# A change to a kernel

A Trainium2 kernel in Tile. Each change is traced through the code before it is run; then its result is given, and at the end why.

## The reference

~~~python
import numpy as np
import jax
import jax.numpy as jnp
def _softmax(x, axis=-1):
    return jax.nn.softmax(x, axis=axis)
def _gelu(x):
    return jax.nn.gelu(x, approximate=True)
def _silu(x):
    return jax.nn.silu(x)
def _sigmoid(x):
    return jax.nn.sigmoid(x)
def _layernorm(x, axis=-1, eps=1e-05):
    m = jnp.mean(x, axis=axis, keepdims=True)
    v = jnp.var(x, axis=axis, keepdims=True)
    return (x - m) / jnp.sqrt(v + eps)
def _scatter_add(tgt, idx, src, axis=0):
    return tgt.at[idx].add(src)
def _segment_sum(src, seg, n):
    return jax.ops.segment_sum(src, seg, n)
kernel_name = 'mk_cond_resid_d1_seqx_r4_d36b50'
def setup_inputs(seed: int=0):
    np.random.seed(seed)
    _w = jnp.asarray
    def _rec_inputs():
        import jax
        import jax.numpy as jnp
        _rk = jax.random.key(seed)
        x = -0.0005207 + 1.001 * jax.random.normal(jax.random.fold_in(_rk, 1), (8, 512, 256), jnp.float32)
        _lenS = 512 - jax.random.randint(jax.random.fold_in(_rk, 7), (8,), 0, max(1, 512 // 4) + 1, jnp.int32)
        _lenS2 = 512 - jax.random.randint(jax.random.fold_in(_rk, 8), (8,), 0, max(1, 512 // 4) + 1, jnp.int32)
        fside_Bx8_0 = jax.random.uniform(jax.random.fold_in(_rk, 11), (8, 8), jnp.float32, 0.0, 0.556406)
        condB_sharedgateprob = jax.random.uniform(jax.random.fold_in(_rk, 12), (8,), jnp.float32, 0.0, 0.794948)
        return (x, fside_Bx8_0, condB_sharedgateprob)
    x, fside_Bx8_0, condB_sharedgateprob = _rec_inputs()
    def _L0_cond_setup():
        import jax, jax.numpy as jnp
        import numpy as np
        E, B, S, D, F = (8, 2, 256, 256, 1024)
        key = jax.random.key(seed)
        ks = jax.random.split(key, 9)
        sc_d = 1.0 / np.sqrt(D)
        sc_f = 1.0 / np.sqrt(F)
        hidden_states = jax.random.normal(ks[0], (B, S, D), dtype=jnp.float32)
        gating_probs = jax.nn.softmax(jax.random.normal(ks[1], (B, E), dtype=jnp.float32), axis=-1)
        shared_gate_prob = jax.nn.sigmoid(jax.random.normal(ks[2], (B, 1), dtype=jnp.float32))
        Wg = jax.random.normal(ks[3], (E, D, F), dtype=jnp.float32) * sc_d
        Wu = jax.random.normal(ks[4], (E, D, F), dtype=jnp.float32) * sc_d
        Wd = jax.random.normal(ks[5], (E, F, D), dtype=jnp.float32) * sc_f
        Sg = jax.random.normal(ks[6], (D, F), dtype=jnp.float32) * sc_d
        Su = jax.random.normal(ks[7], (D, F), dtype=jnp.float32) * sc_d
        Sd = jax.random.normal(ks[8], (F, D), dtype=jnp.float32) * sc_f
        return {'hidden_states': hidden_states, 'gating_probs': gating_probs, 'shared_gate_prob': shared_gate_prob, 'Wg': Wg, 'Wu': Wu, 'Wd': Wd, 'Sg': Sg, 'Su': Su, 'Sd': Sd}
    _L0_cond_all = _L0_cond_setup()
    _L0_cond_in = {k: v for k, v in _L0_cond_all.items() if k in ('Wg', 'Wu', 'Wd', 'Sg', 'Su', 'Sd')}
    del _L0_cond_all
    return {'x': x, 'fside_Bx8_0': fside_Bx8_0, 'condB_sharedgateprob': condB_sharedgateprob, 'L0_cond_Wg': _L0_cond_in['Wg'], 'L0_cond_Wu': _L0_cond_in['Wu'], 'L0_cond_Wd': _L0_cond_in['Wd'], 'L0_cond_Sg': _L0_cond_in['Sg'], 'L0_cond_Su': _L0_cond_in['Su'], 'L0_cond_Sd': _L0_cond_in['Sd']}
def reference(x, fside_Bx8_0, condB_sharedgateprob, L0_cond_Wg, L0_cond_Wu, L0_cond_Wd, L0_cond_Sg, L0_cond_Su, L0_cond_Sd):
    import jax
    import jax.numpy as jnp
    def _L0_cond_ref(hidden_states, gating_probs, shared_gate_prob, Wg, Wu, Wd, Sg, Su, Sd):
        import jax, jax.numpy as jnp
        import numpy as np
        E, B, S, D, F = (8, 2, 256, 256, 1024)
        h = hidden_states
        g = jnp.einsum('bsd,edf->ebsf', h, Wg)
        u = jnp.einsum('bsd,edf->ebsf', h, Wu)
        expert_outs = jnp.einsum('ebsf,efd->ebsd', jax.nn.silu(g) * u, Wd)
        expert_output = jnp.einsum('be,ebsd->bsd', gating_probs, expert_outs)
        shared = jnp.einsum('bsf,fd->bsd', jax.nn.silu(h @ Sg) * (h @ Su), Sd)
        sg = shared_gate_prob[:, :, None]
        return (1.0 - sg) * expert_output + sg * shared
    x = x + _L0_cond_ref(x, fside_Bx8_0, condB_sharedgateprob[:, None], L0_cond_Wg, L0_cond_Wu, L0_cond_Wd, L0_cond_Sg, L0_cond_Su, L0_cond_Sd)
    return x
~~~

## The kernel

This version passes the check below.

~~~python
from contextlib import ExitStack
import concourse.bass as bass
import concourse.tile as tile
from concourse import mybir
from concourse.bass import ts
from concourse.masks import make_identity
from concourse._compat import with_exitstack
F32 = mybir.dt.float32
AF = mybir.ActivationFunctionType
ALU = mybir.AluOpType
PSUM = bass.MemoryType.PSUM
@with_exitstack
def kernel_body(
    ctx: ExitStack,
    tc: tile.TileContext,
    x: bass.AP,
    gates: bass.AP,
    shared_gate: bass.AP,
    Wg: bass.AP,
    Wu: bass.AP,
    Wd: bass.AP,
    Sg: bass.AP,
    Su: bass.AP,
    Sd: bass.AP,
    out: bass.AP,
):
    nc = tc.nc
    B, S, D = x.shape
    E, _, F = Wg.shape
    P = 128
    NT = S // P
    NE = E + 1
    NI = 4
    GRP = F // (NI * P)
    NH = B // NI
    CI = (0.0, 1.0, -1.0, 2.0)
    PAIRS = ((1, 0), (0, 2), (3, 0), (1, 2), (3, 1), (3, 2))
    OWN = (0, 1, 2, 3, 4, 5)
    const = ctx.enter_context(tc.tile_pool(name="const", bufs=1))
    wpool = ctx.enter_context(tc.tile_pool(name="w", bufs=5))
    atpool = ctx.enter_context(tc.tile_pool(name="at", bufs=3))
    upool = ctx.enter_context(tc.tile_pool(name="u", bufs=3))
    xpool = ctx.enter_context(tc.tile_pool(name="xp", bufs=4))
    vpool = ctx.enter_context(tc.tile_pool(name="v", bufs=3))
    bpool = ctx.enter_context(tc.tile_pool(name="b", bufs=2))
    ppool = ctx.enter_context(tc.tile_pool(name="p", bufs=6))
    ddpool = ctx.enter_context(tc.tile_pool(name="dd", bufs=8))
    hpool = ctx.enter_context(tc.tile_pool(name="h", bufs=11))
    sumpool = ctx.enter_context(tc.tile_pool(name="sum", bufs=8))
    tpool = ctx.enter_context(tc.tile_pool(name="t", bufs=2))
    apool = ctx.enter_context(tc.tile_pool(name="ap", bufs=1))
    zpool = ctx.enter_context(tc.tile_pool(name="z", bufs=6))
    spool = ctx.enter_context(tc.tile_pool(name="s", bufs=4))
    dpool = ctx.enter_context(tc.tile_pool(name="d", bufs=2))
    iopool = ctx.enter_context(tc.tile_pool(name="io", bufs=2))
    dram = ctx.enter_context(
        tc.tile_pool(name="dram", bufs=1, space=bass.MemoryType.DRAM)
    )
    ps_g = ctx.enter_context(tc.tile_pool(name="ps_g", bufs=3, space=PSUM))
    ps_o = ctx.enter_context(tc.tile_pool(name="ps_o", bufs=1, space=PSUM))
    ident = const.tile([P, P], F32, name="ident")
    make_identity(nc, ident)
    gp = nc.gpsimd
    ve = nc.vector
    def weights(e):
        return (Wg[e], Wu[e], Wd[e]) if e < E else (Sg, Su, Sd)
    coef = const.tile([P, NE, B], F32, name="coef")
    gt = const.tile([P, B, E], F32, name="gt")
    sgt = const.tile([P, B], F32, name="sgt")
    def load_gates():
        nc.scalar.dma_start(
            gt.rearrange("p b e -> p (b e)"),
            gates.rearrange("b e -> (b e)").partition_broadcast(P),
        )
        nc.scalar.dma_start(sgt, shared_gate.partition_broadcast(P))
    def make_coef():
        rest = const.tile([P, B], F32, name="rest")
        gp.tensor_scalar(rest, sgt, -1.0, 1.0, ALU.mult, ALU.add)
        for e in range(E):
            gp.tensor_tensor(coef[:, e, :], gt[:, :, e], rest, ALU.mult)
        gp.tensor_copy(coef[:, E, :], sgt)
    scratch = {}
    back = {}
    made = []
    xhub = {}
    turned = [False, False]
    po_next = [0]
    held = [False, False]
    def new_po(name, turns=False):
        k = po_next[0]
        if held[k]:
            k = 1 - k
        if not turns:
            po_next[0] = 1 - k
        return ps_o.tile([P, S], F32, tag=f"po{k}", name=name), k
    def turn(bank, blocks):
        for t, block in enumerate(blocks):
            nc.tensor.transpose(bank[:, ts(t, P)], block, ident)
    def load_rows(pool, tag, b):
        rows = []
        for c in range(2):
            t = pool.tile([P, 2, D], F32, tag=tag, name=f"xin{b}_{c}")
            nc.sync.dma_start(
                t, x[b].rearrange("(p t) d -> p t d", t=NT)[:, 2 * c : 2 * c + 2, :]
            )
            rows.append(t)
        return rows
    def turn_x(h, pool, tag, loaded=None):
        rows = loaded or [load_rows(pool, tag, NI * h)]
        for i in range(NI):
            xt = xpool.tile([P, 2, S], F32, tag="x", name=f"x{h}_{i}")
            for n_, k in enumerate((0, 1) if CI[i] == 0.0 else (1, 0)):
                pt, n = new_po(f"ptx{h}_{i}_{k}", h > 0)
                turn(pt, [rows[i][t // 2][:, t % 2, ts(k, P)] for t in range(NT)])
                turned[n] = True
                if k == 1:
                    nc.scalar.copy(xt[:, 1], pt)
                elif CI[i] == 0.0:
                    ve.tensor_copy(xt[:, 0], pt)
                else:
                    ve.scalar_tensor_tensor(
                        xt[:, 0], xt[:, 1], -CI[i], pt, ALU.mult, ALU.add
                    )
                if n_ == 1:
                    xhub[h, i] = xt
                    if len(rows) < NI:
                        rows.append(load_rows(pool, tag, NI * h + i + 1))
                yield
    def make_forms(h, p):
        i, j = PAIRS[p]
        d = CI[i] - CI[j]
        v, b0, b1 = (
            zpool.tile([P, S], F32, tag="z", name=f"f{k}{h}_{p}") for k in range(3)
        )
        ve.tensor_sub(v, xhub[h, i][:, 0], xhub[h, j][:, 0])
        if d != 1.0:
            ve.tensor_scalar(v, v, 1.0 / d, None, ALU.mult)
        ve.tensor_add(b0, v, xhub[h, j][:, 1])
        gp.tensor_tensor(b1, v, xhub[h, i][:, 1], ALU.add)
        made.append((h, p, (v, b0, b1)))
    def store_made():
        for h, p, tiles in made:
            scratch[h, p] = dram.tile([P, 3, S], F32, tag=f"xs{h}_{p}", name=f"xs{h}_{p}")
            for k, t in enumerate(tiles):
                nc.sync.dma_start(scratch[h, p][:, k], t)
        made.clear()
    def x_difference(u, p):
        i, j = PAIRS[p]
        v = vpool.tile([P, S], F32, tag="v", name=f"v{u.name}_{p}")
        if (u.h, p) not in scratch:
            d = CI[i] - CI[j]
            ve.tensor_sub(v, xhub[u.h, i][:, 0], xhub[u.h, j][:, 0])
            if d != 1.0:
                ve.tensor_scalar(v, v, 1.0 / d, None, ALU.mult)
        else:
            nc.sync.dma_start(v, scratch[u.h, p][:, 0])
        u.V[p] = v
    def x_sums(u, p):
        i, j = PAIRS[p]
        v = u.V[p]
        b = bpool.tile([P, 2, S], F32, tag="b", name=f"b{u.name}_{p}")
        if (u.h, p) not in scratch:
            ve.tensor_add(b[:, 0], v, xhub[u.h, j][:, 1])
            gp.tensor_tensor(b[:, 1], v, xhub[u.h, i][:, 1], ALU.add)
            scratch[u.h, p] = dram.tile(
                [P, 3, S], F32, tag=f"xs{u.h}_{p}", name=f"xs{u.h}_{p}"
            )
            u.store.append((scratch[u.h, p], v, b))
        else:
            nc.sync.dma_start(b, scratch[u.h, p][:, 1:3])
        u.VB[p] = b
    def store_forms(u):
        for to, v, b in u.store:
            nc.sync.dma_start(to[:, 0], v)
            nc.sync.dma_start(to[:, 1:3], b)
        u.store = []
    def touch_banks():
        banks = [
            pool.tile([P, S], F32, tag=tag, name=f"touch{tag}{k}")
            for pool, tag, n in ((ps_g, "g0", 3), (ps_g, "g1", 3), (ps_o, "po0", 1), (ps_o, "po1", 1))
            for k in range(n)
        ]
        zero = zpool.tile([P, 2 * S], mybir.dt.bfloat16, tag="z", name="zero")[:, :S]
        ve.memset(zero, 0.0)
        warm = const.tile([P, 1], F32, name="warm")
        nc.scalar.activation(warm, ident[:, 0:1], AF.Silu)
        for bank in banks:
            nc.tensor.matmul(bank, zero[:, 0:P], zero, start=True, stop=True)
    class Unit:
        pass
    units = []
    for h in range(NH):
        for e in range(NE):
            for g in range(GRP):
                u = Unit()
                u.n, u.h, u.e, u.g = len(units), h, e, g
                u.opens = e == 0 and g == 0
                u.closes = e == NE - 1 and g == GRP - 1
                u.name = f"{h}_{e}_{g}"
                u.raw, u.at, u.U, u.W, u.V, u.VB = {}, {}, {}, {}, {}, {}
                u.Ps, u.Ds, u.f, u.bank, u.h_ = {}, {}, {}, {}, {}
                u.sg, u.rows, u.cols, u.X, u.store = {}, {}, {}, {}, []
                u.sums = []
                u.ad, u.Ud, u.Wd = {}, {}, {}
                units.append(u)
    def load_w(u, i):
        t = wpool.tile([P, 2, 2, P], F32, tag="w", name=f"w{u.name}_{i}")
        for m in range(2):
            nc.sync.dma_start(
                t[:, m],
                weights(u.e)[m][:, ts(NI * u.g + i, P)].rearrange(
                    "(k p) f -> p k f", p=P
                ),
            )
        u.raw[i] = t
    def make_at(u, i):
        raw = u.raw[i]
        if CI[i] == 0.0:
            u.at[i] = raw[:, :, 1]
            return
        t = atpool.tile([P, 2, P], F32, tag="at", name=f"at{u.name}_{i}")
        at_of(t, CI[i], raw[:, :, 0], raw[:, :, 1])
        u.at[i] = t
    def at_of(t, c, a, A):
        if c == -1.0:
            gp.tensor_tensor(t, A, a, ALU.subtract)
        else:
            gp.tensor_tensor(t, a, A, ALU.add)
            if c == 2.0:
                gp.tensor_tensor(t, t, a, ALU.add)
    def w_difference(u, p):
        i, j = PAIRS[p]
        U = upool.tile([P, 2, P], F32, tag="u", name=f"u{u.name}_{p}")
        gp.tensor_tensor(U, u.at[i], u.at[j], ALU.subtract)
        u.U[p] = U
    def w_sums(u, p):
        i, j = PAIRS[p]
        d = CI[i] - CI[j]
        W = bpool.tile([P, 2, 2, P], F32, tag="wb", name=f"wb{u.name}_{p}")
        a = [u.raw[k][:, :, 0] for k in (i, j)]
        if d != 1.0:
            for r in range(2):
                nc.scalar.mul(W[:, r], a[r], d)
                a[r] = W[:, r]
        gp.tensor_tensor(W[:, 0], u.U[p], a[0], ALU.subtract)
        gp.tensor_tensor(W[:, 1], a[1], u.U[p], ALU.subtract)
        u.W[p] = W
    def load_d(u):
        t = dpool.tile([P, NI, D], F32, tag="wd", name=f"wd{u.name}")
        r0 = NI * u.g * P
        nc.sync.dma_start(
            t, weights(u.e)[2][r0 : r0 + NI * P].rearrange("(c p) d -> p c d", p=P)
        )
        u.raw_d = t
    def make_ad(u):
        a, A = u.raw_d[:, :, 0:P], u.raw_d[:, :, P : 2 * P]
        t = dpool.tile([P, NI - 1, P], F32, tag="ad", name=f"ad{u.name}")
        for i in range(NI):
            u.ad[i] = A[:, i]
            if CI[i] != 0.0:
                u.ad[i] = t[:, i - 1]
                at_of(u.ad[i], CI[i], a[:, i], A[:, i])
        u.a2 = dpool.tile([P, NI, P], F32, tag="a2", name=f"a2{u.name}", bufs=1)
        nc.scalar.mul(u.a2, a, 2.0)
    def d_forms(u, p):
        i, j = PAIRS[p]
        lo, hi = min(i, j), max(i, j)
        U = upool.tile([P, P], F32, tag="ud", name=f"ud{u.name}_{p}", bufs=6)
        gp.tensor_tensor(U, u.ad[i], u.ad[j], ALU.subtract)
        W = upool.tile([P, 2, P], F32, tag="wd", name=f"wd{u.name}_{p}", bufs=6)
        at, d = U.unsqueeze(1).to_broadcast([P, 2, P]), CI[i] - CI[j]
        for c, a in ((2.0, u.a2), (1.0, u.raw_d)):
            if d >= c:
                gp.tensor_tensor(W, at, a[:, lo : hi + 1 : hi - lo, 0:P], ALU.subtract)
                at, d = W, d - c
        u.Ud[p] = U
        u.Wd[p] = {lo: W[:, 0], hi: W[:, 1]}
    def new_bank(u, m, name):
        return ps_g.tile([P, S], F32, tag=f"g{m}", name=f"{name}{m}_{u.name}")
    def finish(u, m, i, j, bank):
        if m == 0:
            s = spool.tile([P, S], F32, tag="sg", name=f"sg{i}{j}_{u.name}")
            nc.scalar.activation(s, bank, AF.Silu)
            u.sg[i, j] = s
        else:
            b = NI * u.h + j
            t = hpool.tile([P, S], F32, tag="h", name=f"h{i}{j}_{u.name}")
            ve.scalar_tensor_tensor(
                t, u.sg[i, j], coef[:, u.e, b : b + 1], bank, ALU.mult, ALU.mult
            )
            u.h_[i, j] = t
    def P_step(u, i, m):
        bank = new_bank(u, m, f"c{i}{i}")
        u.bank[i, i, m] = bank
        nc.tensor.matmul(
            bank, u.raw[i][:, m, 0], xhub[u.h, i][:, 0], start=True, stop=True
        )
        if i < 3:
            t = ppool.tile([P, S], F32, tag="p", name=f"P{i}{m}_{u.name}")
            nc.scalar.copy(t, bank)
            u.Ps[i, m] = t
        for p, (k, j) in enumerate(PAIRS):
            if max(k, j) == i:
                o = u.Ps[min(k, j), m]
                t = o
                if i < 3:
                    t = zpool.tile([P, S], F32, tag="z", name=f"f{k}{j}{m}_{u.name}")
                if k == i:
                    ve.tensor_sub(t, o, bank)
                else:
                    ve.tensor_sub(t, bank, o)
                u.f[p, m] = t
    def Q_step(u, i, m):
        bank = u.bank[i, i, m]
        nc.tensor.matmul(
            bank, u.at[i][:, m], xhub[u.h, i][:, 1],
            start=False, stop=True, skip_group_check=True,
        )
        finish(u, m, i, i, bank)
        t = ddpool.tile([P, S], F32, tag="dd", name=f"D{i}{m}_{u.name}")
        nc.scalar.copy(t, bank)
        u.Ds[i, m] = t
    def seed(u, p):
        i, j = PAIRS[p]
        for m in range(2):
            u.bank[j, i, m] = new_bank(u, m, f"c{j}{i}")
            nc.scalar.copy(u.bank[j, i, m], u.f[p, m])
    def R1_step(u, p, m):
        i, j = PAIRS[p]
        bank = u.bank[j, i, m]
        nc.tensor.matmul(
            bank, u.U[p][:, m], u.V[p], start=False, stop=True, skip_group_check=True
        )
        other = new_bank(u, m, f"c{i}{j}")
        u.bank[i, j, m] = other
        ve.tensor_sub(other, u.Ds[j, m], bank)
    def R_step(u, p, m, r):
        i, j = PAIRS[p] if r == 0 else PAIRS[p][::-1]
        bank = u.bank[i, j, m]
        nc.tensor.matmul(
            bank, u.W[p][:, r, m], u.VB[p][:, r],
            start=False, stop=True, skip_group_check=True,
        )
        if r == 1:
            ve.tensor_add(bank, bank, u.Ds[j, m])
        finish(u, m, i, j, bank)
    def h_sums(u, p):
        i, j = PAIRS[p]
        u.X[p] = tpool.tile([P, S], F32, tag="t", name=f"X{p}_{u.name}")
        ve.tensor_sub(u.X[p], u.h_[j, i], u.h_[i, j])
        for k, l in ((i, j), (j, i)):
            for which, n in (("rows", k), ("cols", l)):
                u.sums.append((which, n, (k, l)))
    def add_sum(u):
        which, n, at = u.sums.pop(0)
        sums = getattr(u, which)
        first = n not in sums
        if first:
            sums[n] = sumpool.tile([P, S], F32, tag="sum", name=f"{which}{n}_{u.name}")
        gp.tensor_tensor(sums[n], u.h_[n, n] if first else sums[n], u.h_[at], ALU.add)
    def flush_sums(u, which, n):
        while any(w == which and k == n for w, k, _ in u.sums):
            add_sum(u)
    combos = []
    def down(u, acc):
        def tile_of(key):
            acc[key] = apool.tile(
                [P, S], F32, tag=f"acc{key[0]}{key[1]}", name=f"acc{key[0]}{key[1]}_{u.h}"
            )
            return acc[key]
        def put(key, bank, s):
            if key not in acc:
                if s == 1.0:
                    nc.scalar.copy(tile_of(key), bank)
                else:
                    nc.scalar.mul(tile_of(key), bank, s)
            elif s == 1.0:
                ve.tensor_add(acc[key], bank, acc[key])
            elif s == -1.0:
                ve.tensor_sub(acc[key], acc[key], bank)
            else:
                ve.scalar_tensor_tensor(acc[key], bank, s, acc[key], ALU.mult, ALU.add)
        def carried(key, w, b):
            po, k = new_po(f"{key[0]}{key[1]}_{u.name}")
            seeded = key in acc and not turned[k]
            turned[k] = False
            if seeded:
                nc.scalar.copy(po, acc[key])
            nc.tensor.matmul(
                po, w, b, start=not seeded, stop=True, skip_group_check=seeded
            )
            if seeded:
                nc.scalar.copy(acc[key], po)
            else:
                put(key, po, 1.0)
        def single(key, w, b):
            po, k = new_po(f"{key[0]}{key[1]}_{u.name}")
            turned[k] = False
            nc.tensor.matmul(po, w, b, start=True, stop=True)
            return po, k
        def pair(p):
            i, j = PAIRS[p]
            d = CI[i] - CI[j]
            A, k = single(("r", p), u.Wd[p][i], u.h_[i, j])
            put(("B", j), A, 1.0)
            held[k] = True
            yield
            if p in OWN:
                carried(("S", p), u.Wd[p][j], u.h_[j, i])
            else:
                o, _ = single(("s", p), u.Wd[p][j], u.h_[j, i])
                put(("B", i), o, -1.0)
                put(("V", p), o, -1.0)
            yield
            nc.tensor.matmul(
                A, u.Ud[p], u.X[p], start=False, stop=True, skip_group_check=True
            )
            put(("V", p), A, 1.0)
            held[k] = False
            po_next[0] = 1 - k
            if u.closes:
                V, b = acc["V", p], (acc["b", i], acc["b", j])
                if p in OWN:
                    combos.append((V, -1.0, acc["S", p]))
                    combos.append((acc["B", i], -1.0, acc["S", p]))
                combos.append((b[0], 1.0 / d, V))
                combos.append((b[1], -1.0 / d, V))
            yield
        def ends_of(i):
            if CI[i] != 0.0:
                combos.append((acc["B", i], -CI[i], acc["b", i]))
            combos.append((u.h, i, acc))
        for p in range(5):
            yield from pair(p)
        for what in ("p0", "q0", 5, "q1", "p1", "q2", "p2", "q3", "p3"):
            if what == 5:
                yield from pair(5)
                continue
            i = int(what[1])
            if what[0] == "p":
                flush_sums(u, "rows", i)
                carried(("b", i), u.raw_d[:, i, 0:P], u.rows[i])
            else:
                flush_sums(u, "cols", i)
                po, _ = single(("q", i), u.ad[i], u.cols[i])
                put(("B", i), po, 1.0)
            if u.closes and what in ("q0", "p1", "p2", "p3"):
                ends_of(i)
            yield
    def combine():
        to, s, what = combos.pop(0)
        if not isinstance(s, float):
            h, i, acc = to, s, what
            for r in (0, 1):
                ends[h, i, r] = acc["bB"[r], i]
        elif s in (1.0, -1.0):
            ve.tensor_tensor(to, to, what, ALU.add if s > 0 else ALU.subtract)
        else:
            ve.scalar_tensor_tensor(to, what, s, to, ALU.mult, ALU.add)
    BACK = [(0, 1), (0, 0), (1, 1), (2, 1), (1, 0), (2, 0), (3, 1), (3, 0)]
    def block_of(a, b, r):
        return a[b].rearrange("(p t) d -> p t d", t=NT)[:, :, ts(r, P)]
    def load_back(h, i, r, pool=None, tag="io"):
        if (h, i, r) not in back:
            xr = (pool or iopool).tile([P, NT, P], F32, tag=tag, name=f"xr{h}_{i}_{r}")
            nc.sync.dma_start(xr, block_of(x, NI * h + i, r))
            back[h, i, r] = xr
        return back[h, i, r]
    def turn_back(h, i, r):
        b = NI * h + i
        block = ends.pop((h, i, r))
        xr = load_back(h, i, r)
        if h + 1 < NH:
            pt, n = new_po(f"pto{b}_{r}", True)
            turned[n] = True
        else:
            pt = ps_g.tile([P, S], F32, tag=f"g{r}", name=f"pto{b}_{r}")
        turn(pt, [block[:, ts(t, P)] for t in range(NT)])
        ve.tensor_add(xr, pt.rearrange("p (t d) -> p t d", t=NT), xr)
        nc.sync.dma_start(block_of(out, b, r), xr)
        n = BACK.index((i, r)) + 1
        if h + 1 < NH and n < len(BACK):
            load_back(h, *BACK[n])
    HUB_STEPS = [
        (what[0], int(what[1]), int(what[2]))
        for what in "Q00 Q01 P10 P11 P20 P21 Q10 Q11 Q20 Q21 P30 P31 R00 Q30 R01 Q31".split()
    ]
    def gate_up(u, nxt):
        def differences(p):
            x_difference(u, p)
            w_difference(u, p)
        def sums(p):
            x_sums(u, p)
            w_sums(u, p)
        for p, make in ((0, w_difference), (0, w_sums), (1, w_difference), (1, w_sums)):
            make(u, p)
        if u.n:
            make_at(u, 3)
        w_difference(u, 2)
        ahead = ((0, x_difference), (0, x_sums), (1, x_difference), (1, x_sums), (2, x_difference))
        if u.n:
            for p, make in ahead:
                make(u, p)
        step = 0
        for kind, i, m in HUB_STEPS:
            if kind == "P" and i == 3 and m == 0:
                seed(u, 0)
            if kind == "Q":
                Q_step(u, i, m)
            elif kind == "P":
                P_step(u, i, m)
                if u.n == 0 and m == 1 and i in (1, 3):
                    for p, make in ahead[:2] if i == 1 else ahead[2:]:
                        make(u, p)
            else:
                R1_step(u, 0, m)
            step += 1
            if step == 2 and u.n:
                make_ad(u)
            if step in (3, 5, 7, 9, 11, 13) and u.n:
                d_forms(u, (step - 3) // 2)
            yield
        if u.n == 0:
            make_ad(u)
            for p in range(len(PAIRS)):
                d_forms(u, p)
        for p in range(len(PAIRS)):
            last = p + 1 == len(PAIRS)
            if p + 3 < len(PAIRS):
                differences(p + 3)
            if nxt is not None:
                if p >= 2:
                    load_w(nxt, p - 2)
                    if p < 5:
                        make_at(nxt, p - 2)
            store_forms(u)
            if p == 5:
                store_made()
                if nxt is not None:
                    load_d(nxt)
            if not last:
                seed(u, p + 1)
            for m in range(2):
                if not last:
                    R1_step(u, p + 1, m)
                elif nxt is not None:
                    P_step(nxt, 0, m)
                yield
                for r in range(2):
                    R_step(u, p, m, r)
                    if m == 1 and r == 1:
                        h_sums(u, p)
                        if p + 2 < len(PAIRS):
                            sums(p + 2)
                    yield
    HUB = "GGD" * 8
    BLOCK = "GGDGGDGGD"
    ORDER = HUB + BLOCK * 6
    FIRST = "TGGTGGTGG" + "G" * 16 + BLOCK * 5
    TAKE = 22
    ends = {}
    since_close = 1000
    BACK_AT = (4, 7, 10, 13, 15, 18, 21, 24)
    HAND = {mybir.EngineType.PE, mybir.EngineType.Pool}
    by_hand = ExitStack()
    by_hand.enter_context(
        tc.manual_schedule(engines=HAND | {mybir.EngineType.Activation})
    )
    load_gates()
    touch_banks()
    loaded = []
    for i in range(NI):
        loaded.append(load_rows(hpool, "h", i))
        load_w(units[0], i)
    turning = turn_x(0, hpool, "h", loaded)
    for _ in range(2):
        next(turning)
    for m in range(2):
        P_step(units[0], 0, m)
    load_d(units[0])
    make_coef()
    for i in range(NI):
        make_at(units[0], i)
    behind, acc = iter(()), {}
    for u in units:
        final = u.closes
        if u.opens and u.h:
            since_close = 0
        nxt = units[u.n + 1] if u.n + 1 < len(units) else None
        g = gate_up(u, nxt)
        nG = 0
        for what in ORDER if u.n else FIRST:
            if what == "G":
                if nG == TAKE:
                    for _ in behind:
                        pass
                    if u.opens:
                        acc = {}
                    behind = down(u, acc)
                if final and nxt is not None:
                    if nG == 18:
                        turning = turn_x(u.h + 1, iopool, "io")
                    if nG >= 18 and nG % 3 == 0:
                        next(turning, None)
                    if nG in (33, 39, 45):
                        make_forms(u.h + 1, (nG - 33) // 6)
                    if nG in (39, 45, 51):
                        store_made()
                if nG > TAKE and nG % 2 == 0 and len(u.sums) > 0:
                    add_sum(u)
                if nG < TAKE and u.n and units[u.n - 1].sums:
                    add_sum(units[u.n - 1])
                next(g)
                nG += 1
            elif what == "T":
                for _ in range(2):
                    next(turning, None)
            else:
                next(behind, None)
                since_close += 1
                for _ in range(2 if nxt is not None else len(combos)):
                    if combos:
                        combine()
                if since_close in BACK_AT:
                    turn_back(u.h - 1, *BACK[BACK_AT.index(since_close)])
        for _ in g:
            pass
        if u.n == 0:
            by_hand.close()
            by_hand.enter_context(tc.manual_schedule(engines=HAND))
        for _ in turning:
            pass
    for n, at in enumerate(BACK):
        load_back(NH - 1, *at, *((zpool, "z") if n < 6 else (iopool, "io")))
    for _ in behind:
        while combos:
            combine()
    for i, r in ((0, 0), (0, 1), (1, 0), (1, 1), (2, 0), (2, 1), (3, 0), (3, 1)):
        turn_back(NH - 1, i, r)
    by_hand.close()
_INS = [
    "x",
    "fside_Bx8_0",
    "condB_sharedgateprob",
    "L0_cond_Wg",
    "L0_cond_Wu",
    "L0_cond_Wd",
    "L0_cond_Sg",
    "L0_cond_Su",
    "L0_cond_Sd",
]
_OUTS = [((8, 512, 256), "float32")]
def kernel(**inputs):
    import numpy as _np
    import concourse.bacc as _bacc
    import concourse.tile as _tile
    from concourse import mybir as _mybir
    from concourse.bass_utils import run_bass_kernel_spmd as _run
    nc = _bacc.Bacc("TRN2", target_bir_lowering=False, num_devices=1)
    arrays, args = {}, []
    for name in _INS:
        a = _np.ascontiguousarray(inputs[name])
        arrays[f"in_{name}_dram"] = a
        args.append(nc.dram_tensor(f"in_{name}_dram", a.shape, _mybir.dt.from_np(a.dtype), kind="ExternalInput").ap())
    for i, (shape, dtype) in enumerate(_OUTS):
        dt = _mybir.dt.from_np(_np.dtype(dtype))
        args.append(nc.dram_tensor(f"out_{i}_dram", shape, dt, kind="ExternalOutput").ap())
    with _tile.TileContext(nc) as tc:
        kernel_body(tc, *args)
    r = _run(nc, [arrays], core_ids=[0])
    got = tuple(r.results[0][f"out_{i}_dram"] for i in range(len(_OUTS)))
    return got[0]
~~~

## The check

Each version is built for the chip and then run in the instruction-level simulator with its race detector on. The run must end, and the outputs must be finite and agree with the reference within bounds. A version can fail by a data race, a semaphore race, a deadlock, NaN or inf, wrong values, a read of memory that it has not written, or a refusal by the build. The simulator fills memory that was never written with NaN and refuses most reads of bytes that still belong to an earlier tile. Tile gives a tile its slot at its first write; tiles of one tag take their slots in the order in which the code first writes them, while other ready work may be reordered; a deadlock over slots is found when the kernel is built.

## Change 1, to the kernel above

~~~diff
--- before.py
+++ after.py
@@ -35,7 +35,7 @@
     NH = B // NI
     CI = (0.0, 1.0, -1.0, 2.0)
     PAIRS = ((1, 0), (0, 2), (3, 0), (1, 2), (3, 1), (3, 2))
-    OWN = (0, 1, 2, 3, 4, 5)
+    OWN = (0, 1, 2, 3)
     const = ctx.enter_context(tc.tile_pool(name="const", bufs=1))
     wpool = ctx.enter_context(tc.tile_pool(name="w", bufs=5))
     atpool = ctx.enter_context(tc.tile_pool(name="at", bufs=3))
@@ -52,7 +52,7 @@
     zpool = ctx.enter_context(tc.tile_pool(name="z", bufs=6))
     spool = ctx.enter_context(tc.tile_pool(name="s", bufs=4))
     dpool = ctx.enter_context(tc.tile_pool(name="d", bufs=2))
-    iopool = ctx.enter_context(tc.tile_pool(name="io", bufs=2))
+    iopool = ctx.enter_context(tc.tile_pool(name="io", bufs=4))
     dram = ctx.enter_context(
         tc.tile_pool(name="dram", bufs=1, space=bass.MemoryType.DRAM)
     )
@@ -81,8 +81,8 @@
         gp.tensor_copy(coef[:, E, :], sgt)
     scratch = {}
     back = {}
-    made = []
     xhub = {}
+    xdram = {}
     turned = [False, False]
     po_next = [0]
     held = [False, False]
@@ -105,12 +105,11 @@
             )
             rows.append(t)
         return rows
-    def turn_x(h, pool, tag, loaded=None):
-        rows = loaded or [load_rows(pool, tag, NI * h)]
+    def turn_x(h, rows):
         for i in range(NI):
             xt = xpool.tile([P, 2, S], F32, tag="x", name=f"x{h}_{i}")
             for n_, k in enumerate((0, 1) if CI[i] == 0.0 else (1, 0)):
-                pt, n = new_po(f"ptx{h}_{i}_{k}", h > 0)
+                pt, n = new_po(f"ptx{h}_{i}_{k}")
                 turn(pt, [rows[i][t // 2][:, t % 2, ts(k, P)] for t in range(NT)])
                 turned[n] = True
                 if k == 1:
@@ -123,27 +122,57 @@
                     )
                 if n_ == 1:
                     xhub[h, i] = xt
-                    if len(rows) < NI:
-                        rows.append(load_rows(pool, tag, NI * h + i + 1))
                 yield
-    def make_forms(h, p):
-        i, j = PAIRS[p]
-        d = CI[i] - CI[j]
-        v, b0, b1 = (
-            zpool.tile([P, S], F32, tag="z", name=f"f{k}{h}_{p}") for k in range(3)
-        )
-        ve.tensor_sub(v, xhub[h, i][:, 0], xhub[h, j][:, 0])
-        if d != 1.0:
-            ve.tensor_scalar(v, v, 1.0 / d, None, ALU.mult)
-        ve.tensor_add(b0, v, xhub[h, j][:, 1])
-        gp.tensor_tensor(b1, v, xhub[h, i][:, 1], ALU.add)
-        made.append((h, p, (v, b0, b1)))
-    def store_made():
-        for h, p, tiles in made:
-            scratch[h, p] = dram.tile([P, 3, S], F32, tag=f"xs{h}_{p}", name=f"xs{h}_{p}")
-            for k, t in enumerate(tiles):
-                nc.sync.dma_start(scratch[h, p][:, k], t)
-        made.clear()
+    def prepare(h):
+        def tile_of(name):
+            return iopool.tile([P, S], F32, tag="io", name=f"{name}{h}")
+        for i in range(NI):
+            to = xdram[h, i] = dram.tile([P, 2, S], F32, tag=f"xd{h}_{i}", name=f"xd{h}_{i}")
+            rows = load_rows(iopool, "io", NI * h + i)
+            yield
+            yield
+            both = {}
+            for k in (1, 0):
+                pt, n = new_po(f"ptx{h}_{i}_{k}", True)
+                turned[n] = True
+                turn(pt, [rows[t // 2][:, t % 2, ts(k, P)] for t in range(NT)])
+                both[k] = tile_of(f"xt{i}_{k}_")
+                if k == 1 or CI[i] == 0.0:
+                    nc.scalar.copy(both[k], pt)
+                else:
+                    ve.scalar_tensor_tensor(both[0], both[1], -CI[i], pt, ALU.mult, ALU.add)
+                yield
+            yield
+            for k in (1, 0):
+                nc.sync.dma_start(to[:, k], both[k])
+            yield
+        for p, (i, j) in enumerate(PAIRS):
+            d = CI[i] - CI[j]
+            to = dram.tile([P, 3, S], F32, tag=f"xs{h}_{p}", name=f"xs{h}_{p}")
+            at = []
+            for n, k in ((i, 0), (j, 0), (j, 1), (i, 1)):
+                t = tile_of(f"f{p}_{n}_{k}_")
+                nc.sync.dma_start(t, xdram[h, n][:, k])
+                at.append(t)
+            yield
+            yield
+            v = at[0]
+            ve.tensor_sub(v, v, at[1])
+            if d != 1.0:
+                ve.tensor_scalar(v, v, 1.0 / d, None, ALU.mult)
+            yield
+            ve.tensor_add(at[2], v, at[2])
+            gp.tensor_tensor(at[3], v, at[3], ALU.add)
+            yield
+            yield
+            yield
+            for k, n in ((0, 0), (1, 2), (2, 3)):
+                nc.sync.dma_start(to[:, k], at[n])
+            scratch[h, p] = to
+            yield
+    def load_x(h, i):
+        xhub[h, i] = xpool.tile([P, 2, S], F32, tag="x", name=f"x{h}_{i}")
+        nc.sync.dma_start(xhub[h, i], xdram[h, i])
     def x_difference(u, p):
         i, j = PAIRS[p]
         v = vpool.tile([P, S], F32, tag="v", name=f"v{u.name}_{p}")
@@ -346,6 +375,8 @@
         finish(u, m, i, j, bank)
     def h_sums(u, p):
         i, j = PAIRS[p]
+        if not starred(u, p):
+            return
         u.X[p] = tpool.tile([P, S], F32, tag="t", name=f"X{p}_{u.name}")
         ve.tensor_sub(u.X[p], u.h_[j, i], u.h_[i, j])
         for k, l in ((i, j), (j, i)):
@@ -361,7 +392,10 @@
     def flush_sums(u, which, n):
         while any(w == which and k == n for w, k, _ in u.sums):
             add_sum(u)
-    combos = []
+    def starred(u, p):
+        return u.n + 1 < len(units) or p < 4
+    def closes(u, p):
+        return u.closes and starred(u, p) or u.n + 2 == len(units) and p >= 4
     def down(u, acc):
         def tile_of(key):
             acc[key] = apool.tile(
@@ -380,19 +414,23 @@
                 ve.tensor_sub(acc[key], acc[key], bank)
             else:
                 ve.scalar_tensor_tensor(acc[key], bank, s, acc[key], ALU.mult, ALU.add)
-        def carried(key, w, b):
+        def seeded(key, w, b):
             po, k = new_po(f"{key[0]}{key[1]}_{u.name}")
-            seeded = key in acc and not turned[k]
+            full = key in acc and not turned[k]
             turned[k] = False
-            if seeded:
+            if full:
                 nc.scalar.copy(po, acc[key])
             nc.tensor.matmul(
-                po, w, b, start=not seeded, stop=True, skip_group_check=seeded
-            )
-            if seeded:
+                po, w, b, start=not full, stop=True, skip_group_check=full
+            )
+            return po, full
+        def carried(key, w, b):
+            po, full = seeded(key, w, b)
+            if full:
                 nc.scalar.copy(acc[key], po)
             else:
                 put(key, po, 1.0)
+            return po if full else acc[key]
         def single(key, w, b):
             po, k = new_po(f"{key[0]}{key[1]}_{u.name}")
             turned[k] = False
@@ -405,58 +443,55 @@
             put(("B", j), A, 1.0)
             held[k] = True
             yield
-            if p in OWN:
-                carried(("S", p), u.Wd[p][j], u.h_[j, i])
+            args = u.Wd[p][j], u.h_[j, i]
+            if p in OWN and not closes(u, p):
+                carried(("S", p), *args)
             else:
-                o, _ = single(("s", p), u.Wd[p][j], u.h_[j, i])
+                if p in OWN:
+                    o, full = seeded(("S", p), *args)
+                    if not full:
+                        ve.tensor_add(o, o, acc["S", p])
+                else:
+                    o, _ = single(("s", p), *args)
                 put(("B", i), o, -1.0)
                 put(("V", p), o, -1.0)
             yield
             nc.tensor.matmul(
                 A, u.Ud[p], u.X[p], start=False, stop=True, skip_group_check=True
             )
-            put(("V", p), A, 1.0)
+            if closes(u, p):
+                ve.tensor_add(A, A, acc["V", p])
+                put(("b", i), A, 1.0 / d)
+                put(("b", j), A, -1.0 / d)
+            else:
+                put(("V", p), A, 1.0)
             held[k] = False
             po_next[0] = 1 - k
-            if u.closes:
-                V, b = acc["V", p], (acc["b", i], acc["b", j])
-                if p in OWN:
-                    combos.append((V, -1.0, acc["S", p]))
-                    combos.append((acc["B", i], -1.0, acc["S", p]))
-                combos.append((b[0], 1.0 / d, V))
-                combos.append((b[1], -1.0 / d, V))
-            yield
-        def ends_of(i):
-            if CI[i] != 0.0:
-                combos.append((acc["B", i], -CI[i], acc["b", i]))
-            combos.append((u.h, i, acc))
-        for p in range(5):
-            yield from pair(p)
-        for what in ("p0", "q0", 5, "q1", "p1", "q2", "p2", "q3", "p3"):
-            if what == 5:
-                yield from pair(5)
+            yield
+        if u.n + 1 < len(units):
+            order = (0, 1, 2, 3, 4, "p0", "q0", 5, "q1", "p1", "q2", "p2", "q3", "p3")
+        else:
+            order = (0, 1, 2, "q0", "p0", 3, "q3", "p3", "q1", "p1", "q2", "p2")
+        done = {}
+        for what in order:
+            if isinstance(what, int):
+                yield from pair(what)
                 continue
             i = int(what[1])
             if what[0] == "p":
                 flush_sums(u, "rows", i)
-                carried(("b", i), u.raw_d[:, i, 0:P], u.rows[i])
+                done[what] = carried(("b", i), u.raw_d[:, i, 0:P], u.rows[i])
             else:
                 flush_sums(u, "cols", i)
                 po, _ = single(("q", i), u.ad[i], u.cols[i])
                 put(("B", i), po, 1.0)
-            if u.closes and what in ("q0", "p1", "p2", "p3"):
-                ends_of(i)
-            yield
-    def combine():
-        to, s, what = combos.pop(0)
-        if not isinstance(s, float):
-            h, i, acc = to, s, what
-            for r in (0, 1):
-                ends[h, i, r] = acc["bB"[r], i]
-        elif s in (1.0, -1.0):
-            ve.tensor_tensor(to, to, what, ALU.add if s > 0 else ALU.subtract)
-        else:
-            ve.scalar_tensor_tensor(to, what, s, to, ALU.mult, ALU.add)
+                done[what] = po
+            if u.closes and f"p{i}" in done and f"q{i}" in done:
+                if CI[i] != 0.0:
+                    put(("B", i), done[f"p{i}"], -CI[i])
+                for r in (0, 1):
+                    ends[u.h, i, r] = acc["bB"[r], i]
+            yield
     BACK = [(0, 1), (0, 0), (1, 1), (2, 1), (1, 0), (2, 0), (3, 1), (3, 0)]
     def block_of(a, b, r):
         return a[b].rearrange("(p t) d -> p t d", t=NT)[:, :, ts(r, P)]
@@ -469,18 +504,43 @@
     def turn_back(h, i, r):
         b = NI * h + i
         block = ends.pop((h, i, r))
+        pt, n = new_po(f"pto{b}_{r}", True)
+        turned[n] = True
+        turn(pt, [block[:, ts(t, P)] for t in range(NT)])
+        pt = pt.rearrange("p (t d) -> p t d", t=NT)
+        if h + 1 == NH:
+            for c, xr in enumerate(last_rows[i]):
+                part = xr[:, :, ts(r, P)]
+                ve.tensor_add(part, pt[:, 2 * c : 2 * c + 2], part)
+            return
         xr = load_back(h, i, r)
-        if h + 1 < NH:
-            pt, n = new_po(f"pto{b}_{r}", True)
-            turned[n] = True
-        else:
-            pt = ps_g.tile([P, S], F32, tag=f"g{r}", name=f"pto{b}_{r}")
-        turn(pt, [block[:, ts(t, P)] for t in range(NT)])
-        ve.tensor_add(xr, pt.rearrange("p (t d) -> p t d", t=NT), xr)
+        ve.tensor_add(xr, pt, xr)
         nc.sync.dma_start(block_of(out, b, r), xr)
         n = BACK.index((i, r)) + 1
-        if h + 1 < NH and n < len(BACK):
+        if n < len(BACK):
             load_back(h, *BACK[n])
+    last_rows = {}
+    tails = {}
+    def tail_banks(j, pools):
+        tails[j] = [
+            pool.tile([P, 2, D], F32, tag=tag, name=f"tail{j}_{c}")
+            for c, (pool, tag) in enumerate(pools)
+        ]
+    def tail(u, i, j, first):
+        for t in range(NT):
+            bank = tails[j][t // 2][:, t % 2]
+            nc.tensor.matmul(
+                bank, u.h_[i, j][:, ts(t, P)], u.raw_d[:, i],
+                start=first and t % 2 == 0, stop=True, skip_group_check=True,
+            )
+    def store_rows(j):
+        b = NI * (NH - 1) + j
+        for c, xr in enumerate(last_rows[j]):
+            if j in tails:
+                ve.tensor_add(xr, tails[j][c], xr)
+            nc.sync.dma_start(
+                out[b].rearrange("(p t) d -> p t d", t=NT)[:, 2 * c : 2 * c + 2, :], xr
+            )
     HUB_STEPS = [
         (what[0], int(what[1]), int(what[2]))
         for what in "Q00 Q01 P10 P11 P20 P21 Q10 Q11 Q20 Q21 P30 P31 R00 Q30 R01 Q31".split()
@@ -534,10 +594,8 @@
                     if p < 5:
                         make_at(nxt, p - 2)
             store_forms(u)
-            if p == 5:
-                store_made()
-                if nxt is not None:
-                    load_d(nxt)
+            if p == 5 and nxt is not None:
+                load_d(nxt)
             if not last:
                 seed(u, p + 1)
             for m in range(2):
@@ -557,6 +615,18 @@
     BLOCK = "GGDGGDGGD"
     ORDER = HUB + BLOCK * 6
     FIRST = "TGGTGGTGG" + "G" * 16 + BLOCK * 5
+    LAST = (
+        HUB + BLOCK * 4 + "GDGDGDGDGGD" + "GDGDBGDBGDGDGDS"
+        + "BBXBBXBBXXSSS"
+    )
+    ENDS = [(0, 0), (0, 1), (3, 0), (3, 1), (1, 0), (1, 1), (2, 0), (2, 1)]
+    TAILS = [
+        (1, 3, ((ps_g, "g0"), (ps_g, "g1"))),
+        (3, 1, ((ps_g, "g0"), (ps_g, "g0"))),
+        (3, 2, ((ps_o, "po0"), (ps_o, "po1"))),
+        (2, 3, None),
+    ]
+    STORES = [0, 1, 2, 3]
     TAKE = 22
     ends = {}
     since_close = 1000
@@ -572,7 +642,7 @@
     for i in range(NI):
         loaded.append(load_rows(hpool, "h", i))
         load_w(units[0], i)
-    turning = turn_x(0, hpool, "h", loaded)
+    turning = turn_x(0, loaded)
     for _ in range(2):
         next(turning)
     for m in range(2):
@@ -581,7 +651,7 @@
     make_coef()
     for i in range(NI):
         make_at(units[0], i)
-    behind, acc = iter(()), {}
+    behind, acc, ahead = iter(()), {}, prepare(1)
     for u in units:
         final = u.closes
         if u.opens and u.h:
@@ -589,7 +659,7 @@
         nxt = units[u.n + 1] if u.n + 1 < len(units) else None
         g = gate_up(u, nxt)
         nG = 0
-        for what in ORDER if u.n else FIRST:
+        for what in FIRST if u.n == 0 else LAST if nxt is None else ORDER:
             if what == "G":
                 if nG == TAKE:
                     for _ in behind:
@@ -597,15 +667,13 @@
                     if u.opens:
                         acc = {}
                     behind = down(u, acc)
-                if final and nxt is not None:
-                    if nG == 18:
-                        turning = turn_x(u.h + 1, iopool, "io")
-                    if nG >= 18 and nG % 3 == 0:
-                        next(turning, None)
-                    if nG in (33, 39, 45):
-                        make_forms(u.h + 1, (nG - 33) // 6)
-                    if nG in (39, 45, 51):
-                        store_made()
+                if final and nxt is not None and nG in (18, 21, 24, 27):
+                    load_x(u.h + 1, (nG - 18) // 3)
+                if nxt is None and nG == 40:
+                    for i in range(NI):
+                        last_rows[i] = load_rows(
+                            *((zpool, "z") if i < 3 else (iopool, "io")), NI * u.h + i
+                        )
                 if nG > TAKE and nG % 2 == 0 and len(u.sums) > 0:
                     add_sum(u)
                 if nG < TAKE and u.n and units[u.n - 1].sums:
@@ -615,28 +683,32 @@
             elif what == "T":
                 for _ in range(2):
                     next(turning, None)
+            elif what == "B":
+                turn_back(u.h, *ENDS.pop(0))
+            elif what == "X":
+                i, j, pools = TAILS.pop(0)
+                if pools:
+                    tail_banks(j, pools)
+                tail(u, i, j, bool(pools))
+            elif what == "S":
+                store_rows(STORES.pop(0))
             else:
                 next(behind, None)
                 since_close += 1
-                for _ in range(2 if nxt is not None else len(combos)):
-                    if combos:
-                        combine()
-                if since_close in BACK_AT:
+                if ahead is not None and u.n >= 2 and since_close % 2 == 0:
+                    next(ahead, None)
+                if u.opens and since_close in BACK_AT:
                     turn_back(u.h - 1, *BACK[BACK_AT.index(since_close)])
         for _ in g:
             pass
+        if u.closes:
+            for _ in ahead:
+                pass
         if u.n == 0:
             by_hand.close()
             by_hand.enter_context(tc.manual_schedule(engines=HAND))
         for _ in turning:
             pass
-    for n, at in enumerate(BACK):
-        load_back(NH - 1, *at, *((zpool, "z") if n < 6 else (iopool, "io")))
-    for _ in behind:
-        while combos:
-            combine()
-    for i, r in ((0, 0), (0, 1), (1, 0), (1, 1), (2, 0), (2, 1), (3, 0), (3, 1)):
-        turn_back(NH - 1, i, r)
     by_hand.close()
 _INS = [
     "x",
~~~

### Trace

1. Hunks in order.
- `OWN` drops pairs 4 and 5; the "io" tag goes from 2 to 4 slots.
- `made`, `make_forms` and `store_made` go; `xdram` and generator `prepare(h)` fill DRAM tiles `xd…` and `xs…` through "io" tiles and po banks; `load_x` refills tag "x".
- `starred` and `closes` replace `combos`/`combine`; `h_sums` skips pairs 4 and 5 in the last unit.
- `seeded` is split from `carried`; `pair` folds its closing arithmetic into PSUM; the last unit has its own `order`.
- `turn_back` for the last half writes into `last_rows`; `tail_banks`, `tail`, `store_rows`, `LAST`, `ENDS`, `TAILS` and `STORES` finish the kernel.

2. Space. "io" grows by 2 × 2 KiB. The acc tags were b4+B4+S6+V6 = 20 and are now 18, since `("S", 4)` and `("S", 5)` are never made, which returns 2 × 2 KiB. Net growth is 0 bytes. PSUM tags stay at 3+3+1+1 = 8 banks, and [P,2,D] is 2 KiB.

3. Does `prepare(1)` reach its writes before its readers? Its yields are 4×6 + 6×7 = 66. A unit has 8+18 = 26 D, so 13 calls; units 2 to 16 give 195. So `xdram[1,i]` exists before `load_x` at nG 18 in unit 17, and `scratch[1,p]` before unit 18. The x slots are reused after the 16 hub steps, the last readers of `xhub[0,i]`, because `scratch[0,p]` already serves unit 17's differences.

4. `prepare` slots: rows take 2 and `both` takes 2, all 4 slots; the next i waits on transposes and stores that depend on nothing later. A pair takes 4 tiles: v = (x_i0−x_j0)/d in `at[0]`, v+x_j1 in `at[2]`, v+x_i1 in `at[3]`, stored as planes 0, 1, 2. These are the planes `x_difference` and `x_sums` read. For CI=0 both halves are copied; otherwise `both[1]` is written first, then used. The Pool add touches SBUF only.

5. Could a transpose overwrite a held bank? `new_po` takes `1 - k` when `held[k]`, and `turned[n] = True` makes the next `seeded` use start=True. The Trainium skill's PSUM page says a starting write clears the bits of the whole bank, so seeding after four transposes would not be safe; the `turned` test excludes it.

6. Closing arithmetic, unit 17. Formerly V −= S, B_i −= S, b_i += V/d, b_j −= V/d. Now o is S plus the new product: if `full` the PSUM seed adds it, else `ve.tensor_add(o, o, acc["S", p])` does, with one PSUM input. Then B_i −= o, V −= o, A += V, b_i += A/d, b_j −= A/d. Same totals. For p ≥ 4, `closes` fires at n=34, and in unit 35 those pairs are not run. For n=17 every pair is starred and closes.

7. `put(("B", i), done[...], -CI[i])`: is `done` a stale bank? Where CI is nonzero the p step follows the q step, so it is the bank just written, or acc when not full. For i=0 with p0 before q0, CI is 0 and nothing is read. b_i is final there: i=0 needs pairs 0–2, i=1 pairs 0, 3, 4, and pair 5 precedes p2 and p3.

8. Old acc tiles, one slot per tag, against hand-ordered PE in unit 18. After TAKE, step s runs at D 11+s. B0 is rewritten at D12 and its turn is at D4; B2 at D15, turn D13; B1 at D24 (pair 4), turn D10; the new `put(("B", 3), o, -1.0)` of pair 4 at D25, turn D21. The b tiles come in unit 19, after D24. In each case the transpose precedes the rewrite, so no cycle. `ends` also exist: D4 is down step 19, and i=0 ends at 17; D10 is step 25, and i=1 ends at 22.

9. `LAST` counts. G: 16+24+6+6 = 52, the yields of `gate_up`. D: 8+12+5+6 = 31, of which 11 fall before TAKE, leaving 20. The last order yields 4×3+8 = 20, so its final body runs. i=0 ends at step 11, i=3 at 16, i=1 at 18, i=2 at 20. The first B stands after step 16 and asks for (0,0); the rest follow step 20. Each key exists.

10. The h tag in the last unit: 16 tiles over 11 slots, with tails holding h31, h13, h32, h23 (tiles 12 to 15). Tiles 11 to 15 need five releases. By nG 38 `add_sum` has consumed pairs 0 and 1, and down steps 1–6 are emitted by G34, so h00, h11, h10, h01, h02, h20 are free. That is six, without help from the tails.

11. Tail values. The dropped pairs (3,1) and (3,2) owe h[1,3], h[3,1], h[3,2], h[2,3], the four in `TAILS`, each times the full `raw_d[:, i]`. Dropping them from `u.sums` and from `pair` is consistent. Column t·128+p of h is token 4p+t, which matches `last_rows[j][t//2][:, t%2]`.

12. Tail bits: t=0 starts and clears the bank, writing columns 0–255; t=1 without start finds clear bits at 256–511 and overwrites. The (2,3) tail accumulates onto set bits. Two halves, no reseeding between.

13. Tail banks: tail3 takes g0 and g1, tail1 two g0, making 3 of 3; the gate banks were released by Silu and h writes. tail2 takes po0/po1 after the last turns. No later gate matmul needs g0.

14. `last_rows` at nG 40 needs six z slots. Their holders are f for pairs 0, 1, 3; the last is seeded at the start of p=2, about G29. Two io slots are free since unit 18. Row 0 is stored after both its turns; rows 1–3 after their tails.

15. Forecast: no fault followed from any step. The riskiest new access is the rewrite of `acc["B", 3]` by pair 4 in unit 18; `BACK_AT` placing (3,1) at D21 closes it. A pass is expected.

Verdict before the run: it passes the check (chance of passing: 86 in 100).

### Result

The version passed the check.

## Why change 1 passed

A near version gave wrong values:

~~~text
output 0 (8, 512, 256): relative error 2.110e-02 (under 2e-2 is asked for); farthest at (7, 52, 126): 2.090256452560425 for 2.638594388961792
~~~

From that version to this one:

~~~diff
--- before.py
+++ after.py
@@ -532,5 +532,5 @@
             nc.tensor.matmul(
                 bank, u.h_[i, j][:, ts(t, P)], u.raw_d[:, i],
-                start=first, stop=True, skip_group_check=True,
+                start=first and t % 2 == 0, stop=True, skip_group_check=True,
             )
     def store_rows(j):
~~~

The easiest place to break was the accumulation in `tail`. With D = 256, t and t+1 share one bank: t = 0 and 2 write columns 0–255, t = 1 and 3 write 256–511. `start=first and t % 2 == 0` starts each bank once; the odd t finds clear bits and overwrites, so all 512 bits are set when the `(2, 3, None)` tail adds.

The rule comes from the Trainium skill's PSUM page: a starting matmul clears the bits, not the data, of the whole bank, and a matmul without start overwrites where the bit is clear.

With `start=first` the odd t clears the bits of columns 0–255 while their data stays. That does no harm in `tails[1]` and `tails[2]`, written by one tail each. `tails[3]` is written twice: (2,3) then overwrites columns 0–255, and the product of `u.h_[1, 3]` is lost for t = 0 and 2.

The message fits. Output 7 is `NI * (NH - 1) + 3`, and row 52 = 4·13 + 0 is t = 0. Half the rows of one output lose one small term, which suits 2.110e-02 against 2e-2. The count of wrong rows was not run.

On a chip. No chip run of this version is shown, and a pass in the simulator leaves that open.

The trace in hindsight. One sentence of step 9 is false: not all the later B follow step 20, since in `"GDGDBGDBGDGDGDS"` the second B, for (0, 1), stands after step 17. It does no harm, because i=0 ends at step 11 and its key exists. Step 12 decided it: "t=1 without start finds clear bits at 256–511 and overwrites", followed by "The (2,3) tail accumulates onto set bits". The near version differs only in that flag. Step 15 named the rewrite of `acc["B", 3]` as the riskiest access; the near run shows the tail flag was a place that did break. The recounts hold: 66 yields against 195 calls, 52 G, 31 D of which 20 fall after `TAKE`, and D25 after D21. The pass settles, for the simulator, the slot doubts of steps 8, 10, 13 and 14. No step rested on left-out lines.

To carry over. When several matmuls write different columns of one PSUM bank on the same 32-partition quadrants and a later one accumulates onto all of these columns, check that only the first of them starts, since each further start clears the bits of the columns already written.
